# A change to a kernel

A Trainium2 kernel in raw Bass. Each change is traced through the code before it is run; then its result is given, and at the end why.

## The inputs

From the reference program:

~~~python
kernel_name = 'mk_recurrent_d1_jaxref_r8_9545c3'
~~~

The reference program's inputs, by name, type and shape:

~~~text
L0_attn_qkv: float32 [2, 1024, 256]
L0_attn_in_proj: float32 [768, 256]
L0_attn_in_proj_bias: float32 [768]
L0_attn_out_w: float32 [256, 256]
L0_attn_out_b: float32 [256]
L0_attn_alibi_slopes: float32 [16]
L0_ffn_w_norm: float32 [256]
L0_ffn_w_router: float32 [256, 32]
L0_ffn_w_gate: float32 [32, 256, 176]
L0_ffn_w_up: float32 [32, 256, 176]
L0_ffn_w_down: float32 [32, 176, 256]
L0_ffn_sw_gate: float32 [256, 704]
L0_ffn_sw_up: float32 [256, 704]
L0_ffn_sw_down: float32 [704, 256]
L0_ffn_w_shared_gate: float32 [256, 1]
~~~

## The kernel

This version passes the check below. Parts that the changes do not touch are left out, as marked.

~~~python
from contextlib import ExitStack
import concourse.bass as bass
from concourse import mybir
F32 = mybir.dt.float32
F32R = mybir.dt.float32r
BF16 = mybir.dt.bfloat16
I32 = mybir.dt.int32
U32 = mybir.dt.uint32
ALU = mybir.AluOpType
ACT = mybir.ActivationFunctionType
AX_X = mybir.AxisListType.X
P = 128
B, S, D = 2, 1024, 256
T = B * S
NT = T // P
NQ = S // P
KC = D // P
H = 16
DH = D // H
E, TOPK, F, CAP = 32, 4, 176, 128
FE = F // 2
FS = 704
NF = -(-FS // P)
FSZ = [min(P, FS - P * c) for c in range(NF)]
SCALE = float(DH) ** -0.5
# ... lines 26 to 30 left out
UNITS = B * H
SLOTS = 4
# ... lines 33 to 35 left out
BLK = 256
BROWS = 65
O_BANK, AUX = 5, 6
TR, SA, GU, SB, DN = range(5)
# ... lines 40 to 56 left out
DIRECT = UNITS - NQ
def value_order(batch):
# ... lines 59 to 61 left out
    while any(queues.values()):
        c = min((c for c in queues if queues[c]), key=lambda c: (filled[c], -c))
        s, _ = queues[c].pop(0)
# ... lines 65 to 67 left out
def build(nc, x, in_proj, in_b, out_w, out_b, slopes, w_norm, w_router, w_gate, w_up, w_down,
          sw_gate, sw_up, sw_down, w_sg, out):
    ctx = ExitStack()
    with ctx:
        def sb(name, shape, dt=F32):
            return ctx.enter_context(nc.sbuf_tensor(name, shape, dt))
        def sem(name):
            return ctx.enter_context(nc.semaphore(name))
# ... lines 76 to 78 left out
        moe_rows = dram("moe_rows", (T + CAP, D))
        q_parts = dram("q_parts", (3, B * D, S), BF16)
        k_parts = dram("k_parts", (3, B * D, S), BF16)
        q_alibi = dram("q_alibi", (UNITS, 15, S), BF16)
        k_alibi = dram("k_alibi", (UNITS, 15, S), BF16)
        att_rows = dram("att_rows", (B * D, S))
        XN = sb("XN", [P, NT, D])
# ... lines 86 to 88 left out
        XNT = sb("XNT", [P, KC, T])
        XFT = sb("XFT", [P, KC, T])
        SH = XNT[:, :, :].rearrange("p a (t d) -> p (a t) d", d=D)
        ATTS = XN[:, :, :].rearrange("p t d -> p (t d)").rearrange("p (a b s) -> p a b s", b=B, a=KC)
        PROJ = [stf[:, 512 * n:512 * (n + 1)] for n in (0, 1, 4, 5)]
        VS = sb("VS", [P, UNITS, NQ * DH])
        PB = sb("PB", [P, 2, 36 * P])
        pbf = PB[:, :, :].rearrange("p a n -> p (a n)")
        OH = pbf[:, 0:1024].bitcast(BF16).rearrange("p (t k e) -> p t k e", t=NT, k=TOPK)
        PROD = pbf[:, 3072:4096].bitcast(BF16).rearrange("p (t k e) -> p t k e", t=NT, k=TOPK)
# ... lines 99 to 110 stand in the diff
            .rearrange("p (h n c) -> p h n c", h=2, c=CAP)
        MOE = XFT[:, :, :].rearrange("p c n -> p (c n)")
        TANH = [WDS[:, :, :, :].rearrange("p r a d -> p (r a d)")[:, 512 * n:512 * (n + 1)] for n in range(4)]
        TANH += [VS[:, :, :].rearrange("p u n -> p (u n)")[:, 512 * n:512 * (n + 1)] for n in range(4, 8)]
        SWGH = sb("SWGH", [P, KC, FS], F32R)
        SWUH = sb("SWUH", [P, KC, FS], F32R)
        SWGL = sb("SWGL", [P, KC, FS], F32R)
        SWUL = sb("SWUL", [P, KC, FS], F32R)
# ... lines 119 to 125 left out
        IDF = sb("IDF", [P, P])
# ... lines 127 to 131 left out
        SL = sb("SL", [H, 1])
        SLR = sb("SLR", [H, 2])
        SLB = sb("SLB", [H, 3], BF16)
        SLP = sb("SLP", [H, 3])
        vsb = VS[0:H, :, :].rearrange("p u n -> p (u n)").bitcast(BF16).rearrange("p (a s) -> p a s", s=S)
# ... lines 137 to 140 left out
        ET = sb("ET", [P, 2, BLK])
# ... lines 142 to 154 left out
        IOC = sb("IOC", [P, CAP], BF16)
# ... lines 156 to 161 left out
        UL = sb("UL", [P, UNITS])
# ... lines 163 to 170 left out
        VH = sb("VH", [P, 2, NQ, 2 * DH])
        OEV = sb("OEV", [P, SLOTS, 2, P])
        SEL = OEV[:, :, :, :].rearrange("p r t q -> p (r t q)").rearrange("p (k c d) -> p k c d", k=8, c=4)
        XES = sb("XES", [P, 2 * (D + E) + KC * P])
        XE = XES[:, 0:2 * (D + E)].rearrange("p (r d) -> p r d", r=2)
        XET = XES[:, 2 * (D + E):].rearrange("p (c m) -> p c m", c=KC)
# ... lines 177 to 182 stand in the diff
        BREST = VH[0:1, :, :, :].rearrange("p a t d -> p (a t d)")
        BPART = HE[0:1, :, :].rearrange("p a n -> p (a n)").bitcast(BF16)
        ZROW = HS[0:H, 0:2, :].rearrange("p a n -> p (a n)").bitcast(BF16)
# ... lines 186 to 188 left out
        MB = RT[:, :].bitcast(BF16).rearrange("p (t e) -> p t e", e=E)
        QV = [pbf[:, o:o + 512] for o in (4096, 4608, 5120)] + [ET[:, :, :].rearrange("p a n -> p (a n)")]
# ... lines 191 to 193 left out
        XFH = sb("XFH", [P, KC, BLK], F32R)
        XFL = sb("XFL", [P, KC, BLK], F32R)
        SGB = sb("SGB", [P, 2])
        PSB = ctx.enter_context(nc.psum_tensor("PSB", [P, 8, 512], F32))
        psf = PSB[:, :, :].rearrange("p a n -> p (a n)")
# ... lines 199 to 202 left out
        sw_loaded = sem("sw_loaded")
# ... lines 204 to 247 left out
        v_ready = sem("v_ready")
        o_evacuated = sem("o_evacuated")
        o_stored = [sem(f"o_stored{r}") for r in range(SLOTS)]
# ... lines 251 to 257 left out
        aux_ready = [sem(f"aux_ready{b}") for b in range(2)]
        shared_out = sem("shared_out")
        tanh_ready = sem("tanh_ready")
        silu_chain = sem("silu_chain")
        silu_done = sem("silu_done")
        block_ready = sem("block_ready")
        scale_ready = sem("scale_ready")
# ... lines 265 to 270 stand in the diff
        att_loaded = [sem(f"att_loaded{b}") for b in range(B)]
        x_again = [sem(f"x_again{b}") for b in range(B)]
        shared_added = sem("shared_added")
        moe_loaded = [sem(f"moe_loaded{g}") for g in range(NT // 2)]
        fin_gate = sem("fin_gate")
        fin_product = sem("fin_product")
# ... lines 277 to 287 stand in the diff
            def __init__(self, eng, semaphore):
                self.eng, self.semaphore, self.n = eng, semaphore, 0
# ... lines 290 to 293 left out
        def values_of(g):
            b, t = 2 * g // NQ, 2 * g % NQ
            return VS[:, b * H:(b + 1) * H, DH * t:DH * (t + 2)].rearrange("p h (a d) -> p a h d", a=2)
        def products_of(n):
            return bank(n).rearrange("p (a h d) -> p a h d", a=2, d=DH)
# ... lines 299 to 301 left out
        def unit(it, k, per=1, add=0):
            return it * (SLOTS * per) + (per * k + add)
        def turn(it, k, n, per=1, add=0):
            return it * (SLOTS // n * per) + (per * (k // n) + add)
        def aux(it, k, a):
            n = AUX_TASKS * k + a
            return n % 2, it * (SLOTS * AUX_TASKS // 2) + n // 2
        def silu_index(k, task):
            return 10 * (k // SLOTS) + 3 * (k % SLOTS) + (0 if k % SLOTS == 3 else {SA: 0, GU: 1, SB: 2}[task])
        def silu(it, k, task):
            return it * 10 + silu_index(k, task)
        def aux_done(it, k, task):
            if task == TR:
# ... lines 315 to 321 stand in the diff
            for k in range(-LEAD, first):
                phase(0, k)
# ... lines 324 to 326 left out
            for k in range(first + SLOTS * turns, UNITS + 1):
                phase(0, k)
        def exists(it, k):
            return not isinstance(it, int) or 0 <= k < UNITS
        def is_last(it, k):
            return isinstance(it, int) and unit(it, k) == UNITS - 1
        block = ctx.enter_context(nc.Block())
        @block.sync
        def _(sp):
            x_t = x.rearrange("b (t p) d -> p (b t) d", p=P)
            for g in range(4):
                sp.dma_start(XN[:, 4 * g:4 * g + 4, :], x_t[:, 4 * g:4 * g + 4, :]).then_inc(x_loaded[g], 16)
# ... lines 339 to 346 left out
            sp.dma_start(WN[:, :], w_norm.partition_broadcast(P)).then_inc(row_loaded, 16)
            sp.dma_start(BR[:, D:2 * D], out_b.rearrange("(a d) -> a d", a=1)).then_inc(row_loaded, 16)
# ... lines 349 to 359 stand in the diff
            sp.wait_ge(slope_rows_ready, 1)
            sp.wait_ge(int_rows_ready, 5)
            for b in range(B):
                qa = q_alibi[b * H:(b + 1) * H, 3:15].rearrange("h (p r) s -> h p r s", r=4)
                ka = k_alibi[b * H:(b + 1) * H, 3:15].rearrange("h (p r) s -> h p r s", r=4)
                for dst, r, src in ((qa, 0, None), (qa, 2, None), (ka, 1, None), (ka, 3, None),
                                    (ka, 0, 0), (ka, 2, 1), (qa, 1, 2), (qa, 3, 3)):
                    source = SROW if src is None else \
                        IROW[:, src:src + 1, :].broadcast_to([H, 3, S])
                    sp.dma_start(dst[:, :, r, :], source).then_inc(alibi_stored, 16)
                sp.dma_start(k_alibi[b * H:(b + 1) * H, 0:3], ONER.unsqueeze(1).broadcast_to([H, 3, S]))\
                    .then_inc(alibi_stored, 16)
                sp.dma_start(q_alibi[b * H:(b + 1) * H, 0:3], ZROW.unsqueeze(1).broadcast_to([H, 3, S]))\
# ... lines 373 to 375 left out
            sp.dma_start(moe_rows[T:T + CAP], XN[:, 0, :]).then_inc(moe_started, 16)
# ... lines 377 to 394 left out
            def load_operand(t, rows, plan, alibi, u_head, u, semaphore):
                one = rows[:, bass.ds(u_head, DH), :]
                for r, part in enumerate(plan):
                    sp.dma_start(t[r * DH:(r + 1) * DH, :], one[part]).then_inc(semaphore, 16)
                sp.dma_start(t[SHIFT:ROWS, :], alibi[bass.ds(u, 1)].rearrange("a r s -> (a r) s"))\
# ... lines 400 to 403 left out
                load_operand(KS[slot], k_parts, (0, 0, 0, 1, 1, 2), k_alibi, u_head, u, stack_loaded[slot])
            def load_stack(u_head, u, slot):
# ... lines 406 to 414 stand in the diff
            for r in range(RING):
                sp.wait_ge(split_stored[r], 16 * len(range(r, 8, RING)))
# ... lines 417 to 421 left out
            load_queries(DH, 1, 1)
            store_parts(11)
            load_keys(DH, 1, 1)
            for n in range(12, 16):
                store_parts(n)
            for u in (2, 3):
                load_stack(u * DH, u, u)
# ... lines 429 to 434 left out
            def phase(it, k):
                if k >= 1 and exists(it, k + 3):
                    hold(sp, p2_ready, unit(it, k, NQ))
                    load_stack(unit(it, k, DH, 3 * DH), unit(it, k, 1, 3), (k + 3) % SLOTS)
                w = k + LEAD
                if exists(it, w - 1) and exists(it, w + 3):
                    bank_, before = aux(it, w - 1, DN)
                    hold(sp, aux_ready[bank_], before + 1)
                    load_expert(unit(it, w, 1, 3), (w + 3) % SLOTS)
                if isinstance(it, int) and k == UNITS - 1:
# ... lines 445 to 449 left out
                if isinstance(it, int) and k == DIRECT + 1:
                    load_again(0)
                if isinstance(it, int) and k == DIRECT + 2:
                    load_again(1)
            def store_shift(it, k):
                hold(sp, c_turned, unit(it, k, 1, 1))
                rows = QS[k % SLOTS]
                for a in range(3):
                    sp.dma_start(rows[SHIFT + a:SHIFT + a + 1, :].rearrange("o (t q) -> o t q", q=P),
                                 CT[NQ * a:NQ * a + NQ, :]).then_inc(c_rows_ready, 16)
            def store_heads(it, k):
                hold(sp, o_evacuated, unit(it, k, 1, 1))
# ... lines 462 to 467 stand in the diff
                    sp.dma_start(rows[:, c:NQ - c:NQ - 1 - 2 * c, :], OEV[32 * c:32 * c + DH, k % SLOTS, :, :])\
                        .then_inc(o_stored[k % SLOTS], 16)
            def load_again(b):
                heads = H if b == 0 else DIRECT
                for r in range(SLOTS):
                    sp.wait_ge(o_stored[r], 64 * (heads // SLOTS + 1))
# ... lines 474 to 484 stand in the diff
                sp.wait_ge(shared_out, 2 * (UNITS // SLOTS) - 2)
                moe_t = moe_rows[0:T].rearrange("(t p) d -> p t d", p=P)
                for g in range(NT // 2):
                    sp.dma_start(MOE[:, 512 * g:512 * (g + 1)].rearrange("p (t d) -> p t d", d=D), moe_t[:, 2 * g:2 * g + 2, :])\
                        .then_inc(moe_loaded[g], 16)
            for r in range(SLOTS):
# ... lines 491 to 502 stand in the diff
                if n >= 8:
                    pe.wait_ge(pro_free[n % 8], n // 8)
# ... lines 505 to 507 left out
            for m in range(4):
                o = begin(W0 + m)
                for a in range(2):
                    for c in range(KC):
                        src = INW[:, 2 * m + a, c * P:(c + 1) * P] if m < 3 else OW[:, a, c * P:(c + 1) * P]
                        ins = pe.transpose(o[:, (2 * a + c) * P:(2 * a + c + 1) * P], src, IDF[:, :])
                ins.then_inc(pro_ready[(W0 + m) % 8], 1)
            def transpose_rows(base, src_t, ready):
                for g in range(8):
                    o = begin(base + g)
                    pe.wait_ge(ready, 2 * g + 2)
                    for a in range(2):
                        for c in range(KC):
                            ins = pe.transpose(o[:, (2 * a + c) * P:(2 * a + c + 1) * P],
                                               src_t[:, 2 * g + a, c * P:(c + 1) * P], IDF[:, :])
# ... lines 523 to 621 left out
            def pass2(it, k, s, ahead):
# ... lines 623 to 631 left out
                else:
                    pe.wait_ge(exp1_done, UNITS * NQ)
# ... lines 634 to 643 left out
            def values(it, k, batch):
                par = k % 2
                if batch == 0:
                    pe.wait_ge(o_evacuated, unit(it, k))
                    pe.wait_ge(v_ready, unit(it, k, 1, 1))
                    pe.wait_ge(c_turned, unit(it, k, 1, 2) if exists(it, k + 1) else UNITS)
# ... lines 650 to 662 left out
            def aux_begin(it, k, task):
                if task >= 2:
                    pe.wait_ge(*aux_done(it, k, task - 2))
                elif k >= 1:
                    pe.wait_ge(*aux_done(it, k - 1, task + AUX_TASKS - 2))
                b, _ = aux(it, k, task)
                return PSB[:, AUX + b, :], aux_ready[b]
            def c_transpose(it, k):
                pe.wait_ge(c_parts_ready, unit(it, k, 1, 1))
                if k >= 2:
                    pe.wait_ge(c_turned, unit(it, k))
                    pe.wait_ge(o_evacuated, unit(it, k, 1, -1))
                pe.transpose(PSB[0:3 * NQ, O_BANK, C_COL:C_COL + P // 2].bitcast(BF16),
                             C3[:, :, :].rearrange("p a t -> p (a t)"), IDB[:, :]).then_inc(c_flipped, 1)
            def expert_transpose(it, k, o, ready):
                pe.wait_ge(xe_loaded[k % 2], turn(it, k, 2, 16, 16))
                for c in range(KC):
                    ins = pe.transpose(o[:, c * P:(c + 1) * P], XE[:, k % 2, c * P:(c + 1) * P], IDF[:, :])
                ins.then_inc(ready, 1)
            def expert_up(it, k, part):
                slot = k % SLOTS
                b, _ = aux(it, k, GU)
                o, ready = PSB[:, AUX + b, :], aux_ready[b]
                if part == 0:
# ... lines 687 to 703 stand in the diff
            def shared(it, k, task, part):
                slot, which = k % SLOTS, 0 if task == SA else 1
                b, _ = aux(it, k, task)
                o, ready = PSB[:, AUX + b, :], aux_ready[b]
                if part == 0:
                    aux_begin(it, k, task)
                if slot < 3:
                    ch = 2 * slot + which
                    m = FSZ[ch]
                    if k == 0 and ch == 0 and part == 0:
                        pe.wait_ge(sw_loaded, 16 * 10)
                        pe.wait_ge(sw_split, 2 * SLOTS)
                    if ch == 0 and part == 0:
                        pe.wait_ge(block_ready, turn(it, k, SLOTS, 2, 2))
                    high, left = (SWUH, SWUL) if part else (SWGH, SWGL)
                    for c in range(KC):
                        for w, v in ((high, XFH), (high, XFL), (left, XFH)):
                            ins = pe.matmul(o[0:m, part * BLK:(part + 1) * BLK], w[:, c, ch * P:ch * P + m],
                                            v[:, c, :], start=(c == 0 and v is XFH and w is high),
                                            stop=(c == KC - 1 and w is left))
                else:
                    if which == 0 and part == 0:
                        pe.wait_ge(silu_done, silu(it, k, GU))
                    for ch in range(3 * part, 3 * part + 3):
# ... lines 728 to 730 left out
                if part:
                    ins.then_inc(ready, 1)
            def project_part(g, c):
                b, o = 2 * g // NQ, PSB[:, PROJECT_BANK[g], :]
                for a in range(2):
                    t = (2 * g + a) % NQ
                    ins = pe.matmul(o[:, a * D:(a + 1) * D], ATTS[:, c, b, t * P:(t + 1) * P], OWT[:, c, :],
                                    start=(c == 0 and a == 0), stop=(c == KC - 1), skip_group_check=True)
                return ins
            def project(g):
                if g == 0:
                    pe.wait_ge(exp1_done, UNITS * NQ)
                    pe.wait_ge(att_loaded[0], 16)
                if g == 1:
                    pe.wait_ge(ye_ready, UNITS)
                    pe.wait_ge(shared_out, 2 * (UNITS // SLOTS))
                if 3 <= g < 7:
                    pe.wait_ge(part_out, g - 2)
                if g == 4:
                    pe.wait_ge(att_loaded[1], 16)
                if g == 7:
                    pe.wait_ge(exp2_done, UNITS * NQ - 1)
                project_part(g, 0)
                add_bias(PSB[:, PROJECT_BANK[g], :], D)
                if g < NT // 4:
# ... lines 756 to 763 stand in the diff
                for s in range(NQ):
                    if exists(it, k + 2):
                        pass1(it, k + 2, s)
# ... lines 767 to 770 left out
                    if s == 1 and exists(it, w - 1):
                        expert_down(it, w - 1, *aux_begin(it, w - 1, DN))
# ... lines 773 to 777 left out
                        shared(it, w, SA, s - 2)
                    if s in (4, 5) and exists(it, w):
# ... lines 780 to 785 stand in the diff
                        project(s - (NQ - 4))
                    if is_last(it, k) and s in (3, 5, 7):
# ... lines 788 to 793 left out
        def _(act):
            def task(n):
                act.wait_ge(pro_ready[n % 8], n // 8 + 1)
                return bank(n)
            def evacuate(n, dst, src):
                act.activation(dst, src, ACT.Copy).then_inc(pro_free[n % 8], 1)
# ... lines 800 to 804 left out
            for m in range(3):
                n = W0 + m
                evacuate(n, WIT[:, :, 2 * m * P:(2 * m + 2) * P].rearrange("p c (a m) -> p a c m", a=2),
                         task(n).rearrange("p (a c m) -> p a c m", a=2, c=KC))
            evacuate(W0 + 3, OWT[:, :, :].rearrange("p c (a m) -> p a c m", a=2),
                     task(W0 + 3).rearrange("p (a c m) -> p a c m", a=2, c=KC))
            def evacuate_rows(base, dst):
                for g in range(8):
                    n = base + g
                    evacuate(n, dst[:, :, 2 * g * P:(2 * g + 2) * P].rearrange("p c (a m) -> p a c m", a=2),
# ... lines 815 to 817 left out
            def router_exponentials():
                act.wait_ge(router_shifted, 1)
                act.activation(LE[:, :, :], LS0[:, :, :], ACT.Exp).then_inc(router_exp, 1)
                act.activation(SGE[:, :], LG[:, :, E], ACT.Tanh, scale=0.5).then_inc(router_exp, 1)
# ... lines 822 to 824 left out
            def qk(b):
                for j in range(8):
                    n, i, m = qk_task(b, j), 8 * b + j, j % 4
                    scale = SCALE if m < 2 else 1.0
# ... lines 829 to 832 left out
                    act.activation(QV[i % RING], o, ACT.Identity, bias=BQS[:, m:m + 1], scale=scale).then_inc(qv_ready, 1)
# ... lines 834 to 846 left out
            o = task(U0)
            for m in range(KC):
                act.activation(VSUM[:, m, :], o[:, B * m:B * m + B], ACT.Identity, bias=BQS[:, 4 + m:5 + m], scale=FLOOR)\
# ... lines 850 to 872 left out
                act.activation(LEX[:, :], LNS[:, :], ACT.Exp).then_inc(seed_exp, 1)
            def aux_task(it, k, a):
# ... lines 875 to 886 stand in the diff
                slot = k % SLOTS
                if slot < 3:
                    tanh_gate(it, k, task_, FSZ[2 * slot + which])
                else:
                    o = aux_task(it, k, task_)
                    t = turn(it, k, SLOTS, 2, which)
                    act.wait_ge(scale_ready, turn(it, k, SLOTS, 1, 1))
                    dst = SH[:, t, :] if isinstance(t, int) else SH[:, bass.ds(t, 1), :].rearrange("p o d -> p (o d)")
                    act.activation(dst, o[:, 0:D], ACT.Copy, scale=SGB[:, which:which + 1]).then_inc(shared_out, 1)
            def weigh(it, k):
                o = aux_task(it, k, DN)
# ... lines 898 to 900 left out
                act.activation(YE[:, k % 2, :], o[:, 0:D], ACT.Copy,
                               scale=XE[:, k % 2, bass.ds(unit(it, k, 1, D), 1)]).then_inc(ye_ready, 1)
            def projected(g):
                act.wait_ge(fin_mm, g + 1)
                act.activation(PROJ[g], PSB[:, PROJECT_BANK[g], :], ACT.Copy, scale=0.5).then_inc(part_out, 1)
            def tanh_sum(g):
                c = slice(512 * g, 512 * (g + 1))
                if g < NT // 2 - 1:
                    act.wait_ge(moe_loaded[g], 16)
                else:
                    act.wait_ge(fin_z, 1)
                if g == NT // 4:
                    act.wait_ge(v_ready, UNITS)
                act.activation(TANH[g], MOE[:, c], ACT.Tanh, scale=0.5).then_inc(fin_e, 1)
            def phase(it, k):
                w = k + LEAD
                for s in range(NQ):
                    if s == 0 and exists(it, w - 1):
                        shared(it, w - 1, SB)
                    if s == 2 and exists(it, w):
                        o = aux_task(it, w, TR)
                        act.activation(XET[:, :, :].rearrange("p c m -> p (c m)"), o[:, 0:D], ACT.Copy)\
                            .then_inc(xet_ready, 1)
# ... lines 924 to 930 stand in the diff
                        exp_seed(it, k + 1)
                    if s == 1 and exists(it, w - 1):
                        weigh(it, w - 1)
                    if s == 1 and exists(it, k + 1) and not (isinstance(it, int) and k == UNITS - 2):
                        exp_seed(it, k + 1)
                    if exists(it, k + 2):
                        exp1(it, k + 2, s)
                    if isinstance(it, int) and k == UNITS - 2 and s >= NQ - 3:
# ... lines 939 to 957 stand in the diff
            def root(stats, n):
                dve.wait_ge(sqrt_ready, n)
                link(dve.reciprocal(stats[:, 2, :], stats[:, 1, :]))
                link(dve.tensor_tensor(stats[:, 3, :], stats[:, 2, :], stats[:, 2, :], ALU.mult))
                link(dve.tensor_tensor(stats[:, 4, :], stats[:, 3, :], stats[:, 0, :], ALU.mult))
                link(dve.tensor_scalar(stats[:, 3, :], stats[:, 4, :], -0.5, 1.5, ALU.mult, ALU.add))
                link(dve.tensor_tensor(stats[:, 5, :], stats[:, 3, :], stats[:, 2, :], ALU.mult))
# ... lines 965 to 977 left out
            dve.tensor_scalar(NRM[:, 0, :], MV[:, :, 1], LN_EPS, None, ALU.add).then_inc(stat_ready, 1)
            dve.wait_ge(stat_ready, 1)
            link(dve.reciprocal(NR2[:, 2, :], NRM[:, 0, :]))
            link(dve.tensor_tensor(NR2[:, 3, :], MV[:, :, 1], NR2[:, 2, :], ALU.mult))
            dve.tensor_scalar(NR2[:, 0, :], NR2[:, 3, :], RMS_EPS, None, ALU.add).then_inc(stat_ready, 1)
# ... lines 983 to 996 left out
            for t in range(NT):
                dve.tensor_scalar(XN[:, t, :], XN[:, t, :], MV[:, t, 0:1], NRM[:, 5, t:t + 1],
                                  ALU.subtract, ALU.mult).then_inc(xn_ready, 1)
# ... lines 1000 to 1005 left out
            for c in range(KC):
                dve.tensor_scalar(RW[:, c, :], RW[:, c, :], WNC[:, c:c + 1], None, ALU.mult).then_inc(router_scaled, 1)
            dve.wait_ge(xn_ready, NT)
            for t in range(NT):
                dve.scalar_tensor_tensor(out=XF[:, t, :], in0=XN[:, t, :], scalar=NR2[:, 5, t:t + 1],
                                         in1=WN[:, :], op0=ALU.mult, op1=ALU.mult).then_inc(xf_ready, 1)
# ... lines 1012 to 1034 left out
            dve.tensor_tensor(MB[:, :, :], PROD[:, :, 0, :], PROD[:, :, 1, :], ALU.add).then_inc(onehot_ready, 1)
# ... lines 1036 to 1061 left out
            def finish_table():
# ... lines 1063 to 1068 left out
                dve.tensor_scalar(table[:, :, 0], TOK[:, :], -1.0, 0.0, ALU.add, ALU.max).then_inc(pro_free[POS0 % 8], 1)
                link(dve.tensor_scalar(DUMP[:, :], TOK[:, :], 0.0, IOP[:, 1:2], ALU.is_equal, ALU.mult))
                link(dve.tensor_tensor(DUMP[:, :], DUMP[:, :], TOK[:, :], ALU.add))
                dve.tensor_scalar(table[:, :, 1], DUMP[:, :], -1.0, None, ALU.add).then_inc(table_ready, 1)
# ... lines 1073 to 1093 left out
            dve.tensor_reduce(TS[:, :, :], XNT[:, :, :].rearrange("p c (b t) -> p c b t", b=B), AX_X, ALU.add)\
# ... lines 1095 to 1112 left out
            def turn_shift(it, k):
                dve.wait_ge(c_flipped, unit(it, k, 1, 1))
                if k >= 1:
# ... lines 1116 to 1122 stand in the diff
                psum = PSB[0:rows, AUX + b, :]
# ... lines 1124 to 1133 stand in the diff
                if slot == 3:
                    return
                ch = 2 * slot + (0 if task_ == SA else 1)
                if ch == 0 and k >= SLOTS:
# ... lines 1138 to 1143 stand in the diff
                dve.wait_ge(o_stored[slot], turn(it, k, SLOTS, 64, 64))
                u = unit(it, k)
                ul = UL[:, u:u + 1] if isinstance(u, int) else UL[:, bass.ds(u, 1)]
                dve.tensor_scalar(OEV[:, slot, :, :], PSB[:, O_BANK, 0:2 * P].rearrange("p (t q) -> p t q", q=P),
                                  ul, None, ALU.add).then_inc(o_evacuated, 1)
            dve.wait_ge(pro_free[U0 % 8], U0 // 8 + 1)
            def gate(g):
                c = slice(512 * g, 512 * (g + 1))
# ... lines 1152 to 1157 stand in the diff
                dve.wait_ge(fin_gate, g + 1)
                dve.scalar_tensor_tensor(out=TANH[g], in0=PSB[:, PROJECT_BANK[g], :], scalar=0.5, in1=MOE[:, c],
# ... lines 1160 to 1174 stand in the diff
                    if exists(it, k + 2):
                        row_max(it, k + 2, s)
                    if s == 0 and exists(it, w - 1):
                        shared(it, w - 1, SB)
                    if s == 0 and exists(it, k - 1):
# ... lines 1180 to 1200 stand in the diff
        @block.gpsimd
        def _(pool):
            link = Link(pool, pool_self)
            link(pool.memset(IDF[:, :], 0.0))
# ... lines 1205 to 1211 left out
            pool.affine_select(out=IDF[:, :], in_=IDF[:, :], compare_op=ALU.not_equal, fill=1.0, base=0,
# ... lines 1213 to 1250 left out
            def chain(it, k):
# ... lines 1252 to 1256 left out
                pool.tensor_scalar(LNS[:, :], lsum.bitcast(I32), LN_SLOPE, LN_BASE, ALU.mult, ALU.add)\
# ... lines 1258 to 1261 left out
                pool.tensor_tensor(cc, NEGM[:, par, :], LNS[:, :], ALU.add).then_inc(c_chain, 1)
                hold(pool, seed_exp, n + 1)
                pool.tensor_tensor(t, lsum, LEX[:, :], ALU.mult).then_inc(c_chain, 1)
                hold(pool, c_chain, unit(it, k, 11, 2))
                pool.tensor_scalar(t, t, -1.0, None, ALU.add).then_inc(c_chain, 1)
                hold(pool, c_chain, unit(it, k, 11, 3))
                pool.tensor_scalar(a, t, -1 / 3, 0.5, ALU.mult, ALU.add).then_inc(c_chain, 1)
                hold(pool, c_chain, unit(it, k, 11, 4))
                pool.tensor_tensor(a, a, t, ALU.mult).then_inc(c_chain, 1)
                hold(pool, c_chain, unit(it, k, 11, 5))
                pool.tensor_scalar(a, a, -1.0, None, ALU.add).then_inc(c_chain, 1)
                hold(pool, c_chain, unit(it, k, 11, 6))
                pool.tensor_tensor(a, a, t, ALU.mult).then_inc(c_chain, 1)
                hold(pool, c_chain, unit(it, k, 11, 7))
                pool.tensor_tensor(cc, cc, a, ALU.add).then_inc(c_chain, 1)
# ... lines 1277 to 1280 left out
                hold(pool, c_chain, unit(it, k, 11, 10))
                pool.tensor_copy(C3[:, 1, :], t).then_inc(c_chain, 1)
# ... lines 1283 to 1292 stand in the diff
                        .then_inc(sw_split, 1)
            for n in range(V0, V0 + 8):
                pool.wait_ge(pro_free[n % 8], n // 8 + 1)
            def sbuf_cols(tile, start, n):
                return tile[:, start:start + n] if isinstance(start, int) else tile[:, bass.ds(start, n)]
            def prepare_values(it, k):
# ... lines 1299 to 1301 left out
                vflat = VS[:, :, :].rearrange("p u n -> p (u n)")
                pool.tensor_copy(VH[:, par, :, 0:DH],
                                 sbuf_cols(vflat, unit(it, k, NQ * DH), NQ * DH)
                                 .rearrange("p (t d) -> p t d", d=DH)).then_inc(v_ready, 1)
            def gather(it, k):
# ... lines 1307 to 1311 left out
                pool.indirect_dma_start(
                    out=XE[:, par, :], out_offset=None, in_=xf_rows,
                    in_offset=bass.IndirectOffsetOnAxis(ap=IDX[:, slot, 0:1].bitcast(U32), axis=0),
                    bounds_check=T - 1, oob_is_err=False).then_inc(xe_loaded[par], 16)
            def copy_block(it, k):
                c0 = turn(it, k, SLOTS, BLK)
                src = XFT[:, :, c0:c0 + BLK] if isinstance(c0, int) else XFT[:, :, bass.ds(c0, BLK)]
# ... lines 1319 to 1325 left out
            def add_shared(it, k):
# ... lines 1327 to 1329 left out
                rows = moe_rows[bass.ds(turn(it, k, SLOTS, BLK, -BLK), BLK), :].rearrange("(t p) d -> p t d", p=P)
                pool.dma_start(rows, tiles, accum_op=ALU.add).then_inc(shared_added, 16)
            def scatter(it, k):
# ... lines 1333 to 1339 left out
                pool.indirect_dma_start(
                    out=moe_rows, out_offset=bass.IndirectOffsetOnAxis(ap=IDX[:, slot, 1:2].bitcast(U32), axis=0),
                    in_=YE[:, par, :], in_offset=None, bounds_check=T + CAP - 1, oob_is_err=True,
                    compute_op=ALU.add).then_inc(moe_added, 16)
# ... lines 1344 to 1349 left out
            def phase(it, k):
# ... lines 1351 to 1363 left out
                if exists(it, w) and w % SLOTS == SLOTS - 1 and exists(it, w + 1):
                    b, before = aux(it, w - 1, SB)
                    hold(pool, aux_ready[b], before + 1)
# ... lines 1367 to 1380 stand in the diff
def kernel(**inputs):
    import numpy as _np
# ... lines 1383 to 1395 left out
~~~

## The check

Each version is built for the chip and then run in the instruction-level simulator with its race detector on. The run must end, and the outputs must be finite and agree with the reference within bounds. A version can fail by a data race, a semaphore race, a deadlock, NaN or inf, wrong values, a read of memory that it has not written, or a refusal by the build. The simulator fills memory that was never written with NaN and refuses most reads of bytes that still belong to an earlier tile.

## Change 1, to the kernel above

~~~diff
--- before.py
+++ after.py
@@ -99,12 +99,11 @@
         IDS = pbf[:, 1024:3072].bitcast(BF16).rearrange("p (t k w e) -> p t k w e", t=NT, k=TOPK, w=2)
         INW = pbf[:, 0:1536].rearrange("p (a d) -> p a d", a=6)
         OW = pbf[:, 1536:2048].rearrange("p (a d) -> p a d", a=2)
-        XAGAIN = (VS[:, :, :].rearrange("p u n -> p (u n)")[:, 0:NQ * D],
-                  SH[:, 0:NQ, :].rearrange("p t d -> p (t d)"))
+        XAGAIN = SH[:, 0:NQ, :].rearrange("p t d -> p (t d)")
         QS = [STACKS[:, r, :] for r in range(SLOTS)]
         KS = [STACKS[:, SLOTS + r, :] for r in range(SLOTS)]
-        WG = [sb(f"WG{r}", [P, KC, F]) for r in range(SLOTS)]
-        WU = [sb(f"WU{r}", [P, KC, F]) for r in range(SLOTS)]
+        WGU = [sb(f"WGU{r}", [P, KC, 2 * F]) for r in range(SLOTS)]
+        STAGE = [[WGU[r][:, a, :] for r in range(SLOTS)] for a in range(2)]
         WDS = sb("WDS", [P, SLOTS, 2, D])
         WD = [WDS[0:FE, r] for r in range(SLOTS)]
         PLACE = WDS[:, :, :, :].rearrange("p r a d -> p (r a d)").bitcast(BF16)\
@@ -177,6 +176,7 @@
         IDX = sb("IDX", [P, SLOTS, 2], I32)
         RT = sb("RT", [P, BLK])
         HE = sb("HE", [FE, 2, CAP])
+        HN = sb("HN", [CAP, F])
         HS = sb("HS", [P, NF, BLK])
         YE = sb("YE", [P, 2, D])
         BR = YE[0:1, :, :].rearrange("p a d -> p (a d)")
@@ -265,6 +265,8 @@
         idx_ready = sem("idx_ready")
         xe_loaded = [sem(f"xe_loaded{r}") for r in range(2)]
         xet_ready = sem("xet_ready")
+        he_flipped = sem("he_flipped")
+        he_ready = sem("he_ready")
         ye_ready = sem("ye_ready")
         moe_added = sem("moe_added")
         ye_free = sem("ye_free")
@@ -277,11 +279,12 @@
         fin_mm = sem("fin_mm")
         part_out = sem("part_out")
         fin_early = sem("fin_early")
-        early_product = sem("early_product")
+        last_rows = [sem(f"last_rows{c}") for c in range(4)]
         fin_z = sem("fin_z")
         fin_e = sem("fin_e")
         fin_out = sem("fin_out")
         stored = sem("stored")
+        added_out = sem("added_out")
         def bank(n):
             return PSB[:, n % 8, :]
         class Link:
@@ -315,7 +318,9 @@
                 return xet_ready, unit(it, k, 1, 1)
             if task == DN:
                 return ye_ready, unit(it, k, 1, 1)
-            if task != GU and k % SLOTS == 3:
+            if task == GU:
+                return he_ready, unit(it, k, 1, 1)
+            if k % SLOTS == 3:
                 return shared_out, turn(it, k, SLOTS, 2, 1 if task == SA else 2)
             return silu_done, silu(it, k, task) + 1
         def phases(eng, phase, first=2, turns=UNITS // SLOTS - 1):
@@ -349,11 +354,10 @@
             sp.dma_start(BR[:, 0:D], in_b[2 * D:3 * D].rearrange("(a d) -> a d", a=1)).then_inc(row_loaded, 16)
             sp.dma_start(BQK[:, :], in_b.rearrange("(m p) -> p m", p=P),
                          allow_slow_non_contiguous=True).then_inc(row_loaded, 16)
-            for w, places in ((sw_gate, WG), (sw_up, WU)):
+            for w, places in ((sw_gate, STAGE[0]), (sw_up, STAGE[1])):
                 for r in range(SLOTS):
                     a, f0 = r // 2, r % 2 * (FS // 2)
-                    sp.dma_start(places[r][:, :, :].rearrange("p a f -> p (a f)"),
-                                 w[a * P:(a + 1) * P, f0:f0 + FS // 2]).then_inc(sw_loaded, 16)
+                    sp.dma_start(places[r], w[a * P:(a + 1) * P, f0:f0 + FS // 2]).then_inc(sw_loaded, 16)
             sp.dma_start(SWD[:, 0:NF - 1, :], sw_down[0:P * (NF - 1), :].rearrange("(a p) d -> p a d", p=P))\
                 .then_inc(sw_loaded, 16)
             sp.dma_start(SWD[0:FSZ[-1], NF - 1, :], sw_down[P * (NF - 1):FS, :]).then_inc(sw_loaded, 16)
@@ -406,9 +410,9 @@
                 load_queries(u_head, u, slot)
                 load_keys(u_head, u, slot)
             def load_expert(u, slot):
-                sp.dma_start(WG[slot][:, :, :], w_gate[bass.ds(u, 1)].rearrange("o (a p) f -> p (o a) f", p=P))\
+                sp.dma_start(WGU[slot][:, :, 0:F], w_gate[bass.ds(u, 1)].rearrange("o (a p) f -> p (o a) f", p=P))\
                     .then_inc(expert_loaded[slot], 16)
-                sp.dma_start(WU[slot][:, :, :], w_up[bass.ds(u, 1)].rearrange("o (a p) f -> p (o a) f", p=P))\
+                sp.dma_start(WGU[slot][:, :, F:2 * F], w_up[bass.ds(u, 1)].rearrange("o (a p) f -> p (o a) f", p=P))\
                     .then_inc(expert_loaded[slot], 16)
                 sp.dma_start(WD[slot][:, :, :], w_down[bass.ds(u, 1)].rearrange("o (a p) d -> p (o a) d", p=FE))\
                     .then_inc(expert_loaded[slot], 16)
@@ -462,6 +466,11 @@
                 if isinstance(it, int) and k >= DIRECT:
                     d0 = (k - DIRECT) * DH
                     rows = ATTS[d0:d0 + DH, 1, 1, :].rearrange("d (t q) -> d t q", q=P)
+                    if k == UNITS - 1:
+                        for c in (0, 2):
+                            sp.dma_start(rows[:, c:NQ - c:NQ - 1 - 2 * c, :], OEV[32 * c:32 * c + DH, k % SLOTS, :, :])\
+                                .then_inc(last_rows[c], 16)
+                        return
                 else:
                     rows = att_rows[bass.ds(unit(it, k, DH), DH), :].rearrange("d (t q) -> d t q", q=P)
                 for c in range(4):
@@ -474,11 +483,11 @@
                 if b == 0:
                     sp.wait_ge(moe_started, 32)
                     sp.dma_start(ATTS[:, :, 0, :], att_rows[0:D].rearrange("(a p) t -> p a t", p=P)).then_inc(att_loaded[0], 16)
-                    sp.wait_ge(v_ready, H)
+                    sp.dma_start(out[0], x[0]).then_inc(x_again[0], 16)
                 else:
                     sp.dma_start(ATTS[:, 0, 1, :], att_rows[D:D + P]).then_inc(att_loaded[1], 16)
                     sp.wait_ge(shared_added, 16 * (UNITS // SLOTS // 2))
-                sp.dma_start(XAGAIN[b].rearrange("p (t d) -> p t d", d=D), x_t[:, NQ * b:NQ * b + NQ, :]).then_inc(x_again[b], 16)
+                    sp.dma_start(XAGAIN.rearrange("p (t d) -> p t d", d=D), x_t[:, NQ:2 * NQ, :]).then_inc(x_again[1], 16)
             def load_experts_sum():
                 sp.wait_ge(moe_added, 16 * UNITS)
                 sp.wait_ge(shared_added, 16 * (UNITS // SLOTS - 1))
@@ -491,12 +500,14 @@
                 sp.sem_inc(o_stored[r], 64)
             phases(sp, phase, 1, UNITS // SLOTS - 2)
             out_t = out.rearrange("b (t p) d -> p (b t) d", p=P)
-            late = XAGAIN[1].rearrange("p (t d) -> p t d", d=D)
+            late = XAGAIN.rearrange("p (t d) -> p t d", d=D)
             for g in range(NT // 4, NT // 2):
                 t = 2 * g - NQ
                 sp.wait_ge(fin_out, g - NT // 4 + 1)
                 sp.dma_start(out_t[:, 2 * g:2 * g + 2, :], late[:, t:t + 2, :]).then_inc(stored, 16)
-            sp.wait_ge(stored, 16 * (NT // 2))
+            sp.wait_ge(stored, 16 * (NT // 4))
+            sp.wait_ge(added_out, 16 * (NT // 4))
+            sp.wait_ge(x_again[0], 16)
         @block.tensor
         def _(pe):
             def begin(n):
@@ -687,17 +698,20 @@
                     aux_begin(it, k, GU)
                     pe.wait_ge(expert_loaded[slot], turn(it, k, SLOTS, 48, 48))
                     pe.wait_ge(xet_ready, unit(it, k, 1, 1))
-                w = WU[slot] if part else WG[slot]
-                for f in range(2):
-                    for c in range(KC):
-                        ins = pe.matmul(o[0:FE, (2 * part + f) * P:(2 * part + f + 1) * P],
-                                        w[:, c, f * FE:(f + 1) * FE], XET[:, c, :],
-                                        start=(c == 0), stop=(c == KC - 1))
+                ins = pe.matmul(o[:, 0:2 * F], XET[:, part, :], WGU[slot][:, part, :],
+                                start=(part == 0), stop=(part == KC - 1))
                 if part:
                     ins.then_inc(ready, 1)
+            def hidden_transpose(it, k):
+                b, _ = aux(it, k, GU)
+                o = PSB[:, AUX + b, :]
+                pe.wait_ge(silu_done, silu(it, k, GU) + 1)
+                for f in range(2):
+                    ins = pe.transpose(o[0:FE, f * P:(f + 1) * P], HN[:, f * FE:(f + 1) * FE], IDF[:, :])
+                ins.then_inc(he_flipped, 1)
             def expert_down(it, k, o, ready):
                 slot = k % SLOTS
-                pe.wait_ge(silu_done, silu(it, k, GU) + 1)
+                pe.wait_ge(he_ready, unit(it, k, 1, 1))
                 for f in range(2):
                     ins = pe.matmul(o[:, 0:D], HE[:, f, :], WD[slot][:, f, :], start=(f == 0), stop=(f == 1))
                 ins.then_inc(ready, 1)
@@ -756,8 +770,12 @@
                     project_part(g, 1).then_inc(fin_mm, 1)
             def project_last(g):
                 if g == NT // 4:
-                    for r in range(SLOTS):
+                    for r in range(SLOTS - 1):
                         pe.wait_ge(o_stored[r], 64 * (UNITS // SLOTS + 1))
+                    pe.wait_ge(o_stored[SLOTS - 1], 64 * (UNITS // SLOTS))
+                t = 2 * g % NQ
+                for c in (min(t, NQ - 1 - t), min(t + 1, NQ - 2 - t)):
+                    pe.wait_ge(last_rows[c], 16)
                 project_part(g, 1).then_inc(fin_mm, 1)
             def phase(it, k):
                 w = k + LEAD
@@ -780,6 +798,8 @@
                         expert_up(it, w, s - 4)
                     if s == 5 and exists(it, k + 1):
                         c_transpose(it, k + 1)
+                    if s == 7 and exists(it, w):
+                        hidden_transpose(it, w)
                     if s in (6, 7) and exists(it, w):
                         shared(it, w, SB, s - 6)
                     if isinstance(it, int) and k == UNITS - 2 and s >= NQ - 4:
@@ -875,12 +895,12 @@
                 b, before = aux(it, k, a)
                 act.wait_ge(aux_ready[b], before + 1)
                 return PSB[:, AUX + b, :]
-            def tanh_gate(it, k, task_, rows):
+            def tanh_gate(it, k, task_, rows, cols=BLK):
                 z = silu_index(k, task_)
                 o = aux_task(it, k, task_)
                 if z >= 2:
                     act.wait_ge(silu_done, silu(it, k, task_) - 1)
-                act.activation(ET[0:rows, z % 2, :], o[0:rows, 0:BLK], ACT.Tanh, scale=0.5)\
+                act.activation(ET[0:rows, z % 2, 0:cols], o[0:rows, 0:cols], ACT.Tanh, scale=0.5)\
                     .then_inc(tanh_ready, 1)
             def shared(it, k, task_):
                 which = 0 if task_ == SA else 1
@@ -924,7 +944,7 @@
                     if s == 4 and exists(it, w):
                         shared(it, w, SA)
                     if s == 6 and exists(it, w):
-                        tanh_gate(it, w, GU, FE)
+                        tanh_gate(it, w, GU, CAP, F)
                     if exists(it, k):
                         exp2(it, k, s, exists(it, k + 2))
                     if s == 0 and isinstance(it, int) and k == UNITS - 2:
@@ -939,19 +959,17 @@
                         projected(s - (NQ - 3))
                     if isinstance(it, int) and k == UNITS - 1 and s == 0:
                         projected(3)
-                    if isinstance(it, int) and k == UNITS - 1 and s == NQ - 2:
-                        for g in range(2):
-                            tanh_sum(g)
-                    if isinstance(it, int) and k == UNITS - 1 and s == NQ - 1:
-                        for g in range(2, NT // 2 - 1):
+                    if isinstance(it, int) and k == UNITS - 1:
+                        for g in ((0,), (), (1,), (2,), (), (3,), (4,), (5, 6))[s]:
                             tanh_sum(g)
             phases(act, phase)
             tanh_sum(NT // 2 - 1)
-            early = XAGAIN[0].rearrange("p (t d) -> p t d", d=D)
-            out_t = out.rearrange("b (t p) d -> p (b t) d", p=P)
-            for g in range(NT // 4):
-                act.wait_ge(fin_early, g + 1)
-                act.dma_start(out_t[:, 2 * g:2 * g + 2, :], early[:, 2 * g:2 * g + 2, :]).then_inc(stored, 16)
+            act.wait_ge(o_evacuated, UNITS)
+            d0 = (UNITS - 1 - DIRECT) * DH
+            rows = ATTS[d0:d0 + DH, 1, 1, :].rearrange("d (t q) -> d t q", q=P)
+            for c in (1, 3):
+                act.dma_start(rows[:, c:NQ - c:NQ - 1 - 2 * c, :], OEV[32 * c:32 * c + DH, (UNITS - 1) % SLOTS, :, :])\
+                    .then_inc(last_rows[c], 16)
         @block.vector
         def _(dve):
             link = Link(dve, dve_self)
@@ -1116,7 +1134,7 @@
                     dve.wait_ge(c_rows_ready, unit(it, k, 48))
                 dve.tensor_copy(CT[:, :], PSB[0:3 * NQ, O_BANK, C_COL:C_COL + P // 2].bitcast(BF16))\
                     .then_inc(c_turned, 1)
-            def silu_up(it, k, task_, dst, rows):
+            def silu_up(it, k, task_, dst, rows, cols=BLK):
                 b, _ = aux(it, k, task_)
                 z = silu_index(k, task_)
                 n = silu(it, k, task_)
@@ -1124,10 +1142,10 @@
                 if not (isinstance(n, int) and n == 0):
                     dve.wait_ge(silu_done, n)
                 dve.wait_ge(tanh_ready, n + 1)
-                dve.scalar_tensor_tensor(out=RT[0:rows, :], in0=ET[0:rows, z % 2, :], scalar=1.0,
-                                         in1=psum[:, 0:BLK], op0=ALU.add, op1=ALU.mult).then_inc(silu_chain, 1)
+                dve.scalar_tensor_tensor(out=RT[0:rows, 0:cols], in0=ET[0:rows, z % 2, 0:cols], scalar=1.0,
+                                         in1=psum[:, 0:cols], op0=ALU.add, op1=ALU.mult).then_inc(silu_chain, 1)
                 dve.wait_ge(silu_chain, n + 1)
-                dve.scalar_tensor_tensor(out=dst, in0=RT[0:rows, :], scalar=0.5, in1=psum[:, BLK:2 * BLK],
+                dve.scalar_tensor_tensor(out=dst, in0=RT[0:rows, 0:cols], scalar=0.5, in1=psum[:, cols:2 * cols],
                                          op0=ALU.mult, op1=ALU.mult).then_inc(silu_done, 1)
             def shared(it, k, task_):
                 slot = k % SLOTS
@@ -1138,6 +1156,13 @@
                     b, before = aux(it, k - 1, SB)
                     dve.wait_ge(aux_ready[b], before + 1)
                 silu_up(it, k, task_, HS[0:FSZ[ch], ch, :], FSZ[ch])
+            def hidden_turned(it, k):
+                b, _ = aux(it, k, GU)
+                dve.wait_ge(he_flipped, unit(it, k, 1, 1))
+                if exists(it, k - 1):
+                    down, before = aux(it, k - 1, DN)
+                    dve.wait_ge(aux_ready[down], before + 1)
+                dve.tensor_copy(HE[:, :, :].rearrange("p f c -> p (f c)"), PSB[0:FE, AUX + b, 0:2 * P]).then_inc(he_ready, 1)
             def evacuate_heads(it, k):
                 slot = k % SLOTS
                 dve.wait_ge(pv_done, unit(it, k, 2, 2))
@@ -1152,6 +1177,14 @@
                 dve.wait_ge(fin_e, g + 1)
                 dve.scalar_tensor_tensor(out=MOE[:, c], in0=TANH[g], scalar=1.0, in1=MOE[:, c],
                                          op0=ALU.add, op1=ALU.mult).then_inc(fin_gate, 1)
+            def last_sum():
+                c = slice(512 * (NT // 2 - 1), 512 * (NT // 2))
+                dve.wait_ge(moe_loaded[NT // 2 - 1], 16)
+                dve.tensor_tensor(MOE[:, c], MOE[:, c], SH.rearrange("p t d -> p (t d)")[:, c], ALU.add).then_inc(fin_z, 1)
+            def early_product(g):
+                dve.wait_ge(part_out, g + 1)
+                dve.wait_ge(fin_gate, g + 1)
+                dve.tensor_tensor(TANH[g], PROJ[g], MOE[:, 512 * g:512 * (g + 1)], ALU.mult).then_inc(fin_early, 1)
             def product(g):
                 c = slice(512 * g, 512 * (g + 1))
                 dve.wait_ge(fin_mm, g + 1)
@@ -1160,15 +1193,15 @@
                                          op0=ALU.mult, op1=ALU.mult).then_inc(fin_product, 1)
             def add_input(g):
                 n = g - NT // 4
-                x_late = XAGAIN[1][:, 512 * n:512 * (n + 1)]
+                x_late = XAGAIN[:, 512 * n:512 * (n + 1)]
                 dve.wait_ge(x_again[1], 16)
                 dve.wait_ge(fin_product, n + 1)
                 dve.tensor_tensor(x_late, x_late, TANH[g], ALU.add).then_inc(fin_out, 1)
             def phase(it, k):
                 w = k + LEAD
                 for s in range(NQ):
-                    if s == 1 and isinstance(it, int) and k == UNITS:
-                        for g in range(2):
+                    if isinstance(it, int) and k == UNITS and s == 1:
+                        for g in (4, 5):
                             gate(g)
                     if s > 0 and exists(it, k):
                         clamp(it, k, s - 1)
@@ -1180,21 +1213,26 @@
                         clamp(it, k - 1, NQ - 1)
                     if s == 3 and exists(it, k - 1):
                         evacuate_heads(it, k - 1)
+                    if isinstance(it, int) and k == UNITS - 1 and s >= 3:
+                        if s == 4:
+                            last_sum()
+                        else:
+                            gate((0, 0, 1, 2, 3)[s - 3])
                     if s == 4 and exists(it, w):
                         shared(it, w, SA)
                     if s == 5 and exists(it, k + 1):
                         turn_shift(it, k + 1)
                     if s == 6 and exists(it, w):
-                        if exists(it, w - 1):
-                            b, before = aux(it, w - 1, DN)
-                            dve.wait_ge(aux_ready[b], before + 1)
-                        silu_up(it, w, GU, HE[:, :, :].rearrange("p f c -> p (f c)"), FE)
+                        if w >= 1:
+                            dve.wait_ge(he_flipped, unit(it, w))
+                        silu_up(it, w, GU, HN[:, :], CAP, F)
+                    if s == 7 and exists(it, w):
+                        hidden_turned(it, w)
             phases(dve, phase)
-            c = slice(512 * (NT // 2 - 1), 512 * (NT // 2))
-            dve.wait_ge(moe_loaded[NT // 2 - 1], 16)
-            dve.tensor_tensor(MOE[:, c], MOE[:, c], SH.rearrange("p t d -> p (t d)")[:, c], ALU.add).then_inc(fin_z, 1)
-            for g in range(2, NT // 2):
+            for g in range(6, NT // 2):
                 gate(g)
+            for g in range(NT // 4):
+                early_product(g)
             for g in range(NT // 4, NT // 2):
                 product(g)
                 add_input(g)
@@ -1283,10 +1321,10 @@
                 hold(pool, c_chain, unit(it, k, 11, 11))
                 pool.tensor_tensor(C3[:, 2, :], t, C3[:, 1, :], ALU.subtract).then_inc(c_parts_ready, 1)
             pool.wait_ge(sw_loaded, 16 * 10)
-            for places, high, left in ((WG, SWGH, SWGL), (WU, SWUH, SWUL)):
+            for places, high, left in ((STAGE[0], SWGH, SWGL), (STAGE[1], SWUH, SWUL)):
                 for r in range(SLOTS):
                     a, f0 = r // 2, r % 2 * (FS // 2)
-                    w = places[r][:, :, :].rearrange("p a f -> p (a f)")
+                    w = places[r]
                     h = high[:, a, f0:f0 + FS // 2]
                     link(pool.tensor_copy(h, w))
                     pool.tensor_tensor(left[:, a, f0:f0 + FS // 2], w, h.bitcast(F32), ALU.subtract)\
@@ -1367,14 +1405,11 @@
                     copy_block(it, w + 1)
             phases(pool, phase, 1)
             pool.wait_ge(x_again[0], 16)
+            out_t = out.rearrange("b (t p) d -> p (b t) d", p=P)
             for g in range(NT // 4):
-                c = slice(512 * g, 512 * (g + 1))
-                x_early = XAGAIN[0][:, c]
-                pool.wait_ge(part_out, g + 1)
-                pool.wait_ge(fin_gate, g + 1)
-                pool.tensor_tensor(TANH[g], PROJ[g], MOE[:, c], ALU.mult).then_inc(early_product, 1)
-                pool.wait_ge(early_product, g + 1)
-                pool.tensor_tensor(x_early, x_early, TANH[g], ALU.add).then_inc(fin_early, 1)
+                pool.wait_ge(fin_early, g + 1)
+                pool.dma_start(out_t[:, 2 * g:2 * g + 2, :], TANH[g].rearrange("p (t d) -> p t d", d=D), accum_op=ALU.add)\
+                    .then_inc(added_out, 16)
 _INS = ['L0_attn_qkv', 'L0_attn_in_proj', 'L0_attn_in_proj_bias', 'L0_attn_out_w', 'L0_attn_out_b',
         'L0_attn_alibi_slopes', 'L0_ffn_w_norm', 'L0_ffn_w_router', 'L0_ffn_w_gate', 'L0_ffn_w_up',
         'L0_ffn_w_down', 'L0_ffn_sw_gate', 'L0_ffn_sw_up', 'L0_ffn_sw_down', 'L0_ffn_w_shared_gate']
~~~

### Trace

1. Hunks in order.
   - XAGAIN is now only `SH[:, 0:NQ, :]`. WG/WU merge into WGU `[P, KC, 352]`, with STAGE as views of it.
   - New HN `[128, 176]`, 704 bytes per partition.
   - New semaphores he_flipped, he_ready, last_rows[4], added_out. early_product stops being a semaphore.
   - `aux_done` for GU becomes he_ready.
   - The shared-weight staging and expert loads are retargeted.
   - Unit 31's heads are stored on last_rows, c=0,2 by SP and c=1,3 by ACT.
   - `out[0]` is prefilled by a DRAM copy. The final waits change.
   - `expert_up` swaps operands; `hidden_transpose` (PE) and `hidden_turned` (DVE) are added.
   - `project_last` waits change. ACT tanh moves earlier within phase 31, and DVE gates 0 to 3 move into it.
   - Early products move from Pool to DVE. Pool now accumulates into `out` by DMA.

2. Staging. FS//2 = 352 = 2F, so `WGU[r][:, a, :]` is `[128, 352]`. It matches `w[a*P:(a+1)*P, f0:f0+352]` and the split destination `high[:, a, f0:f0+FS//2]`. Eight staged loads plus the two SWD loads give the unchanged 16*10. Both expert loads overwrite both staging halves of a slot, where each formerly overwrote one tensor. The initial hold is omitted; sw_split still ends at 8, and a slot's last split comes from `STAGE[1]`, as it did from WU. The refill waits for DN of w-1, which follows expert_up of that slot in PE order.

3. `expert_up`. Stationary `XET[:, part, :]` is [128 d, 128 tokens] and moving `WGU[slot][:, part, :]` is [128 d, 352]. The output `o[:, 0:352]` is 1408 bytes, inside one bank. start at part 0 and stop at part 1 form one group, spanning s=4 and s=5. Can another group in the bank clear its bits? AUX tasks alternate banks: TR, GU and DN of a unit share one, SA and SB use the other. Nothing else starts in GU's bank meanwhile. Contraction over d accumulates correctly.

4. SiLU. `psum[:, 0:176]` is gate and `psum[:, cols:2*cols]` = 176:352 is up, matching WGU order. ET and RT have 256 columns, so 176 fit. Rows are CAP = 128 in tanh and DVE alike. Each DVE op has one PSUM tensor input, which the Trainium skill's PSUM page permits. HN is fully written before the transposes read it.

5. Transposes. `HN[:, f*88:(f+1)*88]` is [128, 88], giving `o[0:88, f*128:(f+1)*128]`; HE is `[88, 2, 128]`. WD rows are `(a p)` with p = 88, so f*88+p agrees. The transposes overwrite gate/up in the bank. Are those still being read? `pe.wait_ge(silu_done, silu(it, k, GU) + 1)` follows both DVE reads, and tanh_ready precedes them.

6. Reuse of that bank and HE. DN(k) calls `aux_begin`, which waits he_ready k+1. `expert_down` waits it too, so DN neither overwrites the bank under the DVE copy nor reads stale HE. HE's old readers: `hidden_turned` waits DN(k-1) on aux_ready. HN's old readers: at w=1 DVE waits he_flipped ≥ 1, at w=31 ≥ 31; w=0 needs none. No bank conflict here.

7. Does the transpose create a cycle? PE s=7 waits DVE silu at s=6. That needs ACT tanh at s=6, which needs PE's GU increment at s=5. DVE s=6 first takes row_max(k+2, 6), whose pass1 is PE s=6. DVE s=7 takes row_max(k+2, 7), issued by PE before hidden_transpose in s=7. DN is issued in the next phase at s=1, behind he_ready from DVE s=7. No cycle. aux_ready is not incremented by the transpose, so the `aux` counts hold.

8. ET rotation has no wait for z = 0, 1. GU of slot 3 is z=9; the next user of ET half 1 is z=1 in the next block. DN(slot 3) waits he_ready, after he_flipped, after silu_done. The removed silu_done wait in `expert_down` is therefore still implied.

9. Unit 31 store. d0 = (31-24)*16 = 112. Slices: c=0 gives t 0,7; c=1 gives 1,6; c=2 gives 2,5; c=3 gives 3,4. `project_last` g=4 (t 0,1) waits c 0,1; g=5 waits 2,3; g=6 (t 4,5) waits 3,2; g=7 waits 1,0. All are right. o_stored[3] gets the initial 64 plus seven units: 512 = 64*8. Slots 0..2 reach 64*9. DVE's evacuation of unit 31 waits 64*7+64 = 512, reachable. Each last_rows semaphore carries one DMA of 16. ACT waits `o_evacuated, UNITS` before reading OEV.

10. Early output. SP copies x[0] into out[0] on x_again[0], and Pool waits 16 before any accumulating DMA, so prefill and accumulate are ordered. The four accumulations cover disjoint rows. They are issued from GpSimd, where the Trainium skill's DMA page places accumulation. Source TANH[g] is final after fin_early. Values are PROJ (scale 0.5) times (tanh+1)*MOE, plus x: the old formula. Final counts: stored 4 from SP, added_out 4, and x_again[0].

11. TANH[0..3] lies in WDS and is now written from phase 31, s=0. Is WD still read? tanh_sum waits moe_loaded, behind `moe_added, 16 * UNITS`, behind every YE and thus every expert_down. TANH[4] and above lie in VS: the wait `v_ready, UNITS` at g=4 comes before the write. Dropping the `v_ready, H` wait goes with dropping XAGAIN[0] from VS.

12. Gate order. ACT tanh: g0 s0, g1 s2, g2 s3, g3 s5, g4 s6, g5,6 s7. DVE: gate0 s3, last_sum s4, gate1 s5, gate2 s6, gate3 s7, gates 4,5 in phase 32, then 6,7. Each is behind its fin_e count, and fin_gate rises in g order. last_sum supplies fin_z before ACT's tanh_sum(7).

13. last_sum reads SH rows 14, 15 earlier than before. SP waits shared_out only to 14. ACT's weigh(31) comes after shared(31, SB), and moe_loaded needs ye_ready of unit 31. Also, `project(1)` waits shared_out 16 in PE phase 30, before the pv_done that DVE takes for unit 30 at s=3. Ordered.

14. Can ACT block at s=0 of phase 31 for ever? `project(1)` in phase 30 already needs ye_ready 32, so the last expert's weighting precedes phase 31. moe_loaded then depends on Pool's last scatter and on where SP calls `load_experts_sum` within its k == UNITS-1 branch. Those lines (445 to 449, 1351 to 1363) are left out. Were SP to store unit 30's heads first, it would wait for DVE s=3, which may sit behind ACT. The branch opens ahead of the later calls, which fits loading first, but the printed lines do not settle it.

15. Weighing. Shapes, bank hand-over, HE/HN reuse, last_rows coverage and semaphore totals all close. The riskiest new access is the transpose into the GU bank, closed by `pe.wait_ge(silu_done, ...+1)` and by he_ready in `aux_done`. The leftover risk is a stall from the earlier moe_loaded wait in phase 31. The forecast is a pass.

Verdict before the run: it passes the check (chance of passing: 80 in 100).

### Result

The version passed the check. It also gave the right result on a Trainium2 chip.

## Why change 1 passed

A near version failed with a semaphore race:

~~~text
SemaphoreRace: SP (I-760) increments semaphore 230:stored from 64 to 80 and is not ordered after Pool (I-5163)'s wait for it >= 64, which can be met by Pool (I-5143) (incremented it to 16), Pool (I-5145) (incremented it to 32), Pool (I-5147) (incremented it to 48), Pool (I-5149) (incremented it to 64) and also by Pool (I-5145) (incremented it to 32), Pool (I-5147) (incremented it to 48), Pool (I-5149) (incremented it to 64) and this update: on hardware the wait may pass after either.
~~~

From that version to this one:

~~~diff
--- before.py
+++ after.py
@@ -285,4 +285,5 @@
         fin_out = sem("fin_out")
         stored = sem("stored")
+        added_out = sem("added_out")
         def bank(n):
             return PSB[:, n % 8, :]
@@ -505,5 +506,6 @@
                 sp.wait_ge(fin_out, g - NT // 4 + 1)
                 sp.dma_start(out_t[:, 2 * g:2 * g + 2, :], late[:, t:t + 2, :]).then_inc(stored, 16)
-            sp.wait_ge(stored, 16 * (NT // 2))
+            sp.wait_ge(stored, 16 * (NT // 4))
+            sp.wait_ge(added_out, 16 * (NT // 4))
             sp.wait_ge(x_again[0], 16)
         @block.tensor
@@ -1408,5 +1410,5 @@
                 pool.wait_ge(fin_early, g + 1)
                 pool.dma_start(out_t[:, 2 * g:2 * g + 2, :], TANH[g].rearrange("p (t d) -> p t d", d=D), accum_op=ALU.add)\
-                    .then_inc(stored, 16)
+                    .then_inc(added_out, 16)
 _INS = ['L0_attn_qkv', 'L0_attn_in_proj', 'L0_attn_in_proj_bias', 'L0_attn_out_w', 'L0_attn_out_b',
         'L0_attn_alibi_slopes', 'L0_ffn_w_norm', 'L0_ffn_w_router', 'L0_ffn_w_gate', 'L0_ffn_w_up',
~~~

Change 1 moves the early output stores from ACT to Pool, as accumulating DMAs, while SP still stores the late half. The place most easily broken is completion counting.

In the near version both queues incremented `stored`. The message names Pool (I-5163)'s wait for `stored` >= 64, which Pool's four increments (16, 32, 48, 64) can meet. An SP increment ordered neither after the wait nor after the increments that it counted, here 64 to 80, can stand in for one of them. SP's stores follow `fin_out` and do not wait for Pool's. The rule comes from the message: a wait must not be reachable by alternative unordered increments. The Trainium skill's DMA page agrees that DMAs sharing a semaphore can fill each other's count.

No printed Pool line waits on `stored`, so I-5163 is likely a wait added by the build. SP's own old wait, `16 * (NT // 2)` = 128, needed all eight stores and is not the one named.

Here Pool increments only `added_out`, and SP alone increments `stored`. SP ends with `sp.wait_ge(stored, 16 * (NT // 4))` and the same count on `added_out`, 64 each. Before change 1 ACT and SP shared `stored`, but no Pool DMA incremented it.

The data is ordered too: Pool waits for `x_again[0]` >= 16 before accumulating onto the prefilled `out[0]`, in disjoint rows. The near version on a chip: not run.

The trace in hindsight. The forecast was right. Step 10 came nearest: it recorded `stored` 4 from SP and `added_out` 4, and ordered the prefill, but did not ask why two semaphores are needed.

Step 8 is false in "the next user of ET half 1 is z=1 in the next block". `silu_index` adds `10 * (k // SLOTS)`, so after z=9 comes z=11. There `z >= 2` holds, and ACT waits `silu_done` >= 10, which covers z=9.

Step 14 rested on left-out lines (SP's last-unit branch and Pool's phase) and left a stall open; the pass settles it for the simulator, and the chip run gave the right result. Step 13 leaned on `pv_done` placement inside lines left out.

To carry over. When DMAs move to another issuing queue, check that each completion semaphore is not also incremented by a queue whose increment is not counted by a wait on it (including a likely build-added wait for Pool's DMAs) and is ordered neither after that wait nor after the increments that the wait counts.
